# A change to a kernel

A Trainium2 kernel in raw Bass. Each change is traced through the code before it is run; then its result is given, and at the end why.

## The inputs

From the reference program:

~~~python
kernel_name = 'mk_flamingo_gated_d1_seqx_r4_f09ae3'
~~~

The reference program's inputs, by name, type and shape:

~~~text
x: float32 [8, 256, 256]
ctx_1024: float32 [8, 77, 256]
mask_BxS2_bf0: bool [8, 77]
g_xattn: float32 [1]
g_ffn: float32 [1]
L0_xattn_Wq: float32 [256, 256]
L0_xattn_bq: float32 [256]
L0_xattn_Wk: float32 [256, 256]
L0_xattn_bk: float32 [256]
L0_xattn_Wv: float32 [256, 256]
L0_xattn_bv: float32 [256]
L0_xattn_Wo: float32 [256, 256]
L0_xattn_bo: float32 [256]
L0_ffn_gate_w: float32 [8, 256]
L0_ffn_W1: float32 [8, 256, 1024]
L0_ffn_b1: float32 [8, 1024]
L0_ffn_W2: float32 [8, 1024, 256]
L0_ffn_b2: float32 [8, 256]
L0_ffn_sW1: float32 [256, 1024]
L0_ffn_sb1: float32 [1024]
L0_ffn_sW2: float32 [1024, 256]
L0_ffn_sb2: float32 [256]
~~~

## The kernel

This version passes the check below. Parts that the changes do not touch are left out, as marked.

~~~python
from contextlib import ExitStack
import concourse.bass as bass
from concourse import mybir
F32 = mybir.dt.float32
F32R = mybir.dt.float32r
BF16 = mybir.dt.bfloat16
I32 = mybir.dt.int32
U8 = mybir.dt.uint8
ALU = mybir.AluOpType
ACT = mybir.ActivationFunctionType
AX_X = mybir.AxisListType.X
P = 128
EPS = 1e-5
MASKED = -4e30
FAR = 99.0
def each(engine, first, end, body):
    if end - first == 1:
        body(first)
    elif end > first:
        with engine.Fori(first, end) as i:
            body(i)
# ... lines 22 to 32 left out
):
    B, SQ, D = x.shape
    SK = ctx.shape[1]
    H = 16
    DH = D // H
    E, _, F = W1.shape
    NT = B * SQ // P
    TB = SQ // P
    C = D // P
    FC = F // P
    HC = H // C
    CTX = B * SK
    SCALE = float(DH) ** -0.5
    HK = H * SK
    CHUNKS, NPAIR = [], 0
    for j in range(0, HK, P):
        h0, h1 = j // SK, (min(j + P, HK) - 1) // SK + 1
        CHUNKS.append((h0, h1, NPAIR, min(P, HK - j)))
# ... lines 51 to 56 stand in the diff
    NA = NT // 2
    NB = NT - NA
    NR = (TOP * NT * P + E * (P - 1)) // P
    TILES = NA + NR + NB
    R0, R1 = NA, NA + NR
    PH = E + 2
    rows = nc.dram_tensor("routed_x", (NR * P, D), F32, kind="Internal").ap()
    routed_y = nc.dram_tensor("routed_y", (NR * P, D), F32, kind="Internal").ap()
    x_v = x.rearrange("b (j p) d -> p (b j) d", p=P)
    out_v = out.rearrange("b (j p) d -> p (b j) d", p=P)
    ctx_v = ctx.rearrange("b k d -> (b k) d")
    rows_v = rows.rearrange("(t p) d -> t p d", p=P)
    y_v = routed_y.rearrange("(t p) d -> t p d", p=P)
    chunked = lambda w: w.rearrange("(c p) n -> p c n", p=P)
    W1_v = W1.rearrange("e (c p) f -> e p c f", p=P)
    W2_v = W2.rearrange("e (c p) h -> e p c h", p=P)
    with ExitStack() as stack:
        def sb(name, shape, dt=F32, where=stack):
            return where.enter_context(nc.sbuf_tensor(name, shape, dt))
        def sem(name):
            return stack.enter_context(nc.semaphore(name))
        xres = sb("xres", [P, NT, D])
# ... lines 79 to 86 left out
        ident = sb("ident", [P, P])
        ones = sb("ones", [P, P], BF16)
        before = sb("before", [P, P], BF16)
# ... lines 90 to 92 left out
        zeros = sb("zeros", [P, D])
        zeros_bf = sb("zeros_bf", [1, H * (DH + 1)], BF16)
        ones_bf = sb("ones_bf", [1, P], BF16)
        eps = sb("eps", [P, 1])
# ... lines 97 to 99 left out
        tgate = sb("tgate", [P, 2])
        logits = sb("logits", [P, NT, E])
        slot = sb("slot", [P, TOP, NT], I32)
        share = sb("share", [P, TOP, NT])
        phase_of = sb("phase_of", [1, TILES], I32)
        first_tile = sb("first_tile", [1, PH], I32)
        first_half = sb("first_half", [1, PH], I32)
# ... lines 107 to 112 left out
        wq, wo = (a(n, [P, C, D]) for n in ("wq", "wo"))
        bqT, bkT = a("bqT", [P, C]), a("bkT", [P, C])
        bv_bc, bo_bc = a("bv_bc", [P, D]), a("bo_bc", [P, D])
        gate_r = a("gate_r", [E, D])
        gateT = a("gateT", [P, C, E])
        headmask = a("headmask", [P, HC])
        mask_u8 = a("mask_u8", [1, CTX], U8)
        mask_bf = a("mask_bf", [1, CTX], BF16)
        NCT = (CTX + P - 1) // P
        front = a("front", [P, NCT * D])
        ctx_r = front[:].rearrange("p (t d) -> p t d", d=D)
        kTh = a("kTh", [P, C, CTX], F32R)
        kTl = a("kTl", [P, C, CTX], F32R)
# ... lines 126 to 132 left out
        early = spread_v[:].rearrange("p b n d -> p (b n d)")
        ctxT = early[:, 0:C * CTX].rearrange("p (c n) -> p c n", c=C)
        wk, wv = (early[:, C * CTX + n * C * D:C * CTX + (n + 1) * C * D].rearrange("p (c n) -> p c n", c=C)
                  for n in range(2))
        stats = a("stats", [P, NT, 6])
        mv = a("mv", [P, NT, 2])
        lnv = a("lnv", [P, NT])
        rstd = a("rstd", [P, NT])
        nw = a("nw", [P, 3, NT])
# ... lines 142 to 161 left out
        yrow = sb("yrow", [P, D])
# ... lines 163 to 165 left out
        tile_i = sb("tile_i", [1, TILES, PH - 1], I32)
        tile_f = sb("tile_f", [1, TILES, PH - 1])
# ... lines 168 to 177 left out
        ebase = sb("ebase", [P, E])
        starts = sb("starts", [1, PH])
        started = sb("started", [1, TILES, PH - 1])
        phase_f = sb("phase_f", [1, TILES])
        onplace = sb("onplace", [P, TOP, NT, E])
        posf = sb("posf", [P, TOP, NT])
        lead = sb("lead", [P, 2, NT])
        half = sb("half", [P, 2, NT])
        ps = stack.enter_context(nc.psum_tensor("ps", [P, 8, 512], F32))
        HG = (6, 6, 4)
        p_s12 = ps[:, 0:2, 0:HG[0] * SK].rearrange("p n (h k) -> p n h k", k=SK)
        p_s3 = ps[:, 2, 0:HG[2] * SK].rearrange("p (h k) -> p h k", k=SK)
        H12 = HG[0] + HG[1]
        score_parts = ((0, 0, 6, 0, 0), (0, 6, 8, 1, 0), (1, 0, 4, 1, 2 * SK), (1, 4, 8, 2, 0))
        part_bank = (3, 4, 3)
        spread_bank = (6, 7, 3, 4, 6, 7, 6, 6)
        p_in = ps[:, 5, 0:D]
# ... lines 195 to 213 stand in the diff
        S = {n: sem(n) for n in names}
        xrow_in = [sem(f"xrow_in{n}") for n in range(2)]
        g_in = [sem(f"g_in{j}") for j in range(NB)]
        block = stack.enter_context(nc.Block())
        def met(engine):
            engine.wait_ge(S["zero_set"], 1)
        @block.sync
        def _(sp):
            sp.dma_start(ctx_r[:, 0:NCT - 1, :],
# ... lines 223 to 238 stand in the diff
            def load_rows(i, parity, kind):
                if not isinstance(i, int) or i >= 2:
                    sp.wait_ge(S["xT_ps"], i - 1)
                if kind == "routed":
                    src = rows_v[bass.ds(i - R0, 1)].rearrange("o p d -> (o p) d")
                else:
                    src = x2[:, bass.ds(i if kind == "early" else i - NR, 1), :].rearrange("p o d -> p (o d)")
                sp.dma_start(xrow[:, parity, :], src).then_inc(xrow_in[parity], 16)
            each(sp, 0, NA, keep_x2)
# ... lines 248 to 253 stand in the diff
            in_pairs(sp, R0, R1, lambda i, parity: load_rows(i, parity, "routed"))
            sp.wait_ge(S["x2_out"], 16 * NT)
            in_pairs(sp, R1, TILES, lambda i, parity: load_rows(i, parity, "late"))
            def store_out(j):
                sp.wait_ge(S["out_ready"], TOP * j + TOP)
                sp.dma_start(out_v[:, bass.ds(2 * j, 2), :], xres[:, bass.ds(2 * j, 2), :]).then_inc(S["out_stored"], 16)
            each(sp, 0, NB - 1, store_out)
            sp.wait_ge(S["y_done"], NT)
            store_out(NB - 1)
            sp.wait_ge(S["out_stored"], 16 * NB)
            sp.wait_ge(S["rows_zeroed"], 16)
        @block.gpsimd
        def _(pool):
            def load_w1(p, src):
                pool.dma_start(stage1[:], src).then_inc(S["stage1_in"], 16)
            def load_w2(p, src):
                pool.dma_start(stage2[:], src).then_inc(S["stage2_in"], 16)
            sW1_v, sW2_v = chunked(sW1), chunked(sW2)
            pool.memset(ident[:], 0.0).then_inc(S["consts"], 1)
            pool.memset(ones[:], 1.0).then_inc(S["consts"], 1)
            pool.memset(before[:], 1.0).then_inc(S["consts"], 1)
            pool.memset(headmask[:], 1.0).then_inc(S["consts"], 1)
            pool.memset(pairmask[:], 1.0).then_inc(S["consts"], 1)
            pool.memset(earlier[:], 1.0).then_inc(S["consts"], 1)
            pool.iota(iota_i[:], pattern=[[1, E]], base=0, channel_multiplier=0).then_inc(S["consts"], 1)
            pool.wait_ge(S["consts"], 7)
            pool.affine_select(out=ident[:], in_=ident[:], compare_op=ALU.not_equal, fill=1.0, base=0,
                               pattern=[[-1, P]], channel_multiplier=1).then_inc(S["consts"], 1)
            pool.affine_select(out=before[:], in_=before[:], compare_op=ALU.is_gt, fill=0.0, base=0,
                               pattern=[[1, P]], channel_multiplier=-1).then_inc(S["consts"], 1)
            pool.affine_select(out=headmask[:], in_=headmask[:], compare_op=ALU.is_ge, fill=0.0, base=0,
                               pattern=[[-DH, HC]], channel_multiplier=1).then_inc(S["consts"], 1)
            for j, (h0, h1, pair, _) in enumerate(CHUNKS):
                m = pairmask[:, pair:pair + h1 - h0]
                ge = pool.affine_select(out=m, in_=m, compare_op=ALU.is_ge, fill=0.0, base=j * P - h0 * SK,
                                        pattern=[[-SK, h1 - h0]], channel_multiplier=1)
            ge.then_inc(S["consts"], 1)
            pool.affine_select(out=earlier[:], in_=earlier[:], compare_op=ALU.is_gt, fill=0.0, base=0,
                               pattern=[[1, E], [-1, E]], channel_multiplier=0).then_inc(S["consts"], 1)
            pool.wait_ge(S["consts"], 12)
            pool.affine_select(out=headmask[:], in_=headmask[:], compare_op=ALU.is_ge, fill=0.0, base=DH - 1,
                               pattern=[[DH, HC]], channel_multiplier=-1).then_inc(S["consts"], 1)
            for j, (h0, h1, pair, _) in enumerate(CHUNKS):
                m = pairmask[:, pair:pair + h1 - h0]
# ... lines 298 to 309 stand in the diff
                    for whole, part in ((kTh, kdh), (kTl, kdl)):
                        pool.tensor_tensor(
                            part[:, b % 2, c, :, :],
                            whole[:, c, b * SK:(b + 1) * SK].bitcast(F32).unsqueeze(1).to_broadcast([P, HC, SK]),
                            headmask[:].unsqueeze(2).to_broadcast([P, HC, SK]), ALU.mult
                        ).then_inc(S["kd_ready"], 1)
            def load_hi1(s, src):
                pool.dma_start(w1h[:, bass.ds(s, 1), :, :].rearrange("p o c f -> p (o c) f"), src
# ... lines 318 to 321 left out
            def split_w1(p, s):
# ... lines 323 to 326 left out
                pool.tensor_tensor(lo, stage1[:], hi.bitcast(F32), ALU.subtract).then_inc(S["split_w1"], 1)
                met(pool)
                pool.wait_ge(S["split_w1"], p + 1)
            def split_w2(p, s):
# ... lines 331 to 333 left out
                pool.tensor_tensor(both[:, :, D:2 * D], stage2[:], both[:, :, 0:D].bitcast(F32),
                                   ALU.subtract).then_inc(S["split_w2"], 1)
                met(pool)
                pool.wait_ge(S["split_w2"], p + 1)
            def load_b1(s, src):
                pool.dma_start(b1bc[:, bass.ds(s, 1), :].rearrange("p o f -> p (o f)"), src).then_inc(S["b1_in"], 16)
            def load_b2(s, src):
                pool.dma_start(b2bc[:, bass.ds(s, 1), :].rearrange("p o f -> p (o f)"), src).then_inc(S["b2_in"], 16)
# ... lines 342 to 353 left out
            pool.wait_ge(S["zero_set"], 1)
# ... lines 355 to 374 left out
            ready_1(1)
            key_diag(4)
            split_w2(1, 1)
            load_w2(2, expert_w2(1))
            ready_2(1)
# ... lines 380 to 386 stand in the diff
            for t in range(NT):
                for k in range(TOP):
                    pool.indirect_dma_start(
                        out=rows, out_offset=bass.IndirectOffsetOnAxis(ap=slot[:, k, t:t + 1], axis=0),
                        in_=x2[:, t, :], in_offset=None).then_inc(S["scattered"], 16)
            def phase(p, s, bias, here, ahead):
                first = pool.value_load(first_tile[0:1, bass.ds(p - 1, 1)], min_val=R0, max_val=R1)
                halves = pool.value_load(first_half[0:1, bass.ds(p - 1, 1)], min_val=2 * R0, max_val=2 * R1)
# ... lines 395 to 410 left out
            pool.wait_ge(S["tables_set"], 1)
# ... lines 412 to 415 left out
            pool.wait_ge(S["y_stored"], 16 * NR)
            for t in range(NT):
                for k in range(TOP):
# ... lines 419 to 421 left out
                    ).then_inc(g_in[t // 2], 16)
        @block.tensor
        def _(pe):
            mm = nc.tensor.matmul
            pe.wait_ge(S["consts"], 8)
            pe.wait_ge(S["ctx_in"], 32)
            for k in range(NCT):
                n = min(P, CTX - k * P)
                dst = ps[:, k, :]
                for c in range(C):
                    last = nc.tensor.transpose(dst[:, c * P:c * P + n], ctx_r[0:n, k, c * P:(c + 1) * P],
                                               ident[0:n, 0:n])
                last.then_inc(S["ctxT_ps"], 1)
# ... lines 435 to 461 stand in the diff
                    last = nc.tensor.transpose(p_x[:, c, :], xrow[:, parity, c * P:(c + 1) * P], ident[:])
                last.then_inc(S["xT_ps"], 1)
            def turn_hidden(i):
                for n in range(2):
                    pe.wait_ge(S["h_act"], 2 * i + n + 1)
                    for c in range(FC // 2):
                        last = nc.tensor.transpose(p_hT[:, n, c, :], hid[:, n, c * P:(c + 1) * P], ident[:])
                    last.then_inc(S["hT_ps"], 1)
            def up(i, p, s):
                pe.wait_ge(S["w1_ready"], p + 1)
                pe.wait_ge(S["xT_lo"], i + 1)
                for n in range(2):
                    if not isinstance(i, int) or i >= 1:
                        pe.wait_ge(S["h_add"], 2 * i - 1 + n)
                    part = lambda w, c: w[:, bass.ds(s, 1), c, n * (F // 2):(n + 1) * (F // 2)].rearrange(
# ... lines 477 to 482 left out
            def down(i, p, s):
# ... lines 484 to 487 left out
                for c in range(FC):
                    part = lambda n: w2hl[:, bass.ds(s, 1), c, 0:n].rearrange("p o f -> p (o f)")
# ... lines 490 to 504 left out
            def scores(t):
# ... lines 506 to 510 left out
                for c, h0, h1, n, col in score_parts:
                    dst = ps[:, n, col:col + (h1 - h0) * SK]
# ... lines 513 to 578 left out
            def step(t):
# ... lines 580 to 619 left out
                    queries(t + 2)
                if ok(t - 1):
                    project(t - 1)
                if known and t == NT:
# ... lines 624 to 642 stand in the diff
            each(pe, 3, NT - 2, step)
            for t in range(NT - 2, NT + 3):
                step(t)
            def places():
                pe.wait_ge(S["chosen_set"], 1)
                mm(p_place, before[:], chosen[:], start=True, stop=False)
                for u in range(NT):
                    last = mm(p_place[:, u + 1:NT + 1, :], ones[:],
                              chosen[:, u:u + 1, :].to_broadcast([P, NT - u, E]), start=False, stop=u == NT - 1)
                last.then_inc(S["rank_ps"], 1)
# ... lines 653 to 659 left out
            def tile(i, parity, now=None, last=None, between=None):
                known = isinstance(i, int)
                turn_hidden(i - 1)
                if not known or i < TILES:
                    up(i, *(now or phase_at(i)))
                if between:
                    between()
                if not known or i < TILES - 1:
                    turn_rows(i + 1, 1 - parity)
                down(i - 1, *(last or phase_at(i - 1)))
# ... lines 670 to 672 left out
            in_pairs(pe, 2, R0, lambda i, parity: tile(i, parity, (0, 0), (0, 0)))
            pe.wait_ge(S["tables_set"], 2)
            tile(R0, R0 % 2)
            in_pairs(pe, R0 + 1, TILES - 1, tile)
            tile(TILES - 1, (TILES - 1) % 2)
            tile(TILES, TILES % 2)
        @block.scalar
# ... lines 680 to 712 stand in the diff
            def queries(t):
                act.wait_ge(S["q_ps"], t + 1)
                if not isinstance(t, int) or t >= 1:
                    act.wait_ge(S["s_ps"], t)
                for c in range(C):
                    last = act.activation(qTh[:, c, :], p_in[:, c * P:(c + 1) * P], ACT.Identity, bias=bqT[:, c:c + 1])
                last.then_inc(S["q_hi"], 1)
            def exponent(t):
                act.wait_ge(S["p_sub"], t + 1)
                act.activation(front[:, 0:H * SK], front[:, 0:H * SK], ACT.Exp, scale=SCALE).then_inc(S["p_exp"], 1)
            def turned_probs(t, g):
# ... lines 724 to 727 left out
                act.activation(probT[:, j0:j1, :], ps[:, part_bank[g], 0:(j1 - j0) * P].rearrange(
                    "p (j q) -> p j q", q=P), ACT.Copy).then_inc(S["pt_sb"], 1)
            def turned_heads(t):
                act.wait_ge(S["oT_ps"], t + 1)
                act.activation(oT[:].rearrange("p c q -> p (c q)"), p_wo, ACT.Copy).then_inc(S["oT_sb"], 1)
            def rows_hi(i):
                act.wait_ge(S["xT_ps"], i + 1)
                act.activation(xTh[:], p_x, ACT.Copy).then_inc(S["xT_hi"], 1)
            def turned_x2(t):
# ... lines 737 to 739 left out
                act.activation(x2T[:].rearrange("p c q -> p (c q)"), p_in, ACT.Copy).then_inc(S["x2T_sb"], 1)
            def deviation(t):
                act.wait_ge(S["mv2_done"], t + 1)
                act.activation(lnv2[:], mv2[:, 1:2], ACT.Ln, bias=eps[:, 0:1]).then_inc(S["ln2_log"], 1)
# ... lines 744 to 746 left out
                act.activation(r2[:], lnv2[:], ACT.Exp, scale=-0.5).then_inc(S["r2_done"], 1)
# ... lines 748 to 754 left out
                act.activation(nw2[:, 3:4], nw2[:, 2:3], ACT.Copy, scale=r2[:, 0:1]).then_inc(S["nw_d"], 1)
            def step(t):
# ... lines 757 to 768 left out
                if ok(t + 2):
                    norm_in(t + 2)
                    queries(t + 2)
                if ok(t + 1):
# ... lines 773 to 781 stand in the diff
            step(1)
            each(act, 2, NT - 2, step)
            for t in range(NT - 2, NT + 2):
                step(t)
            def hidden_hi(i):
                for n in range(2):
                    act.wait_ge(S["hT_ps"], 2 * i + n + 1)
                    act.activation(hTh[:, n * (FC // 2):(n + 1) * (FC // 2), :], p_hT[:, n, :, :],
                                   ACT.Copy).then_inc(S["hT_hi"], 1)
# ... lines 791 to 794 left out
            def store_y(i):
                act.wait_ge(S["y_sum"], i + 1)
                act.dma_start(y_v[bass.ds(i - R0, 1)].rearrange("o p d -> (o p) d"), yrow[:]).then_inc(S["y_stored"], 16)
            def tile(i, store=False):
                known = isinstance(i, int)
                if not known or i >= 1:
                    hidden_hi(i - 1)
                if store:
                    store_y(i - 2)
                if not known or i < TILES:
                    gelu(i)
                if not known or i < TILES - 1:
                    rows_hi(i + 1)
            tile(0)
            tile(1)
            act.wait_ge(S["share_in"], 1)
            act.activation(lead[:, 1, :], lead[:, 0, :], ACT.Tanh, scale=0.5).then_inc(S["share_tanh"], 1)
# ... lines 812 to 817 left out
        def _(dve):
            tt, ts, stt = dve.tensor_tensor, dve.tensor_scalar, dve.scalar_tensor_tensor
            dve.memset(zeros[:], 0.0).then_inc(S["zero_set"], 1)
            dve.memset(eps[:], EPS)
            dve.memset(neg_eps[:], -0.5 * EPS)
            dve.memset(one_half[:], 1.5)
            dve.memset(vals[:], 1.0).then_inc(S["mask_set"], 1)
            dve.memset(ones_bf[:], 1.0)
            dve.memset(zeros_bf[:], 0.0)
            dve.wait_ge(S["consts"], 8)
# ... lines 828 to 869 stand in the diff
                return ap[:, bass.ds(t, 1), :].rearrange("p o d -> p (o d)")
            def norm_in(t):
                if not isinstance(t, int) or t >= 1:
                    dve.wait_ge(S["xnT_ps"], t)
                ts(xn[:], row(xres, t), row(mv, t)[:, 0:1], col(rstd, t), ALU.subtract, ALU.mult
# ... lines 875 to 881 left out
            def score_max(t):
                dve.wait_ge(S["s_ps"], t + 1)
                dve.tensor_reduce(smax[:, 0:H12].rearrange("p (n h) -> p n h", n=2), p_s12, AX_X, ALU.max)
                dve.tensor_reduce(smax[:, H12:H], p_s3, AX_X, ALU.max).then_inc(S["s_max"], 1)
            def score_sub(t):
# ... lines 887 to 892 left out
                tt(prob[:, H12:H, :], p_s3, smax[:, H12:H].unsqueeze(2).to_broadcast([P, HG[2], SK]),
                   ALU.subtract).then_inc(S["p_sub"], 1)
            def normalise(t):
# ... lines 896 to 900 left out
                tt(o_n[:].rearrange("p (h d) -> p h d", d=DH), p_o[:, :, 0:DH],
                   rsum[:].unsqueeze(2).to_broadcast([P, H, DH]), ALU.mult).then_inc(S["o_norm"], 1)
            def spread_out(q):
# ... lines 904 to 908 left out
                src = ps[:, spread_bank[q], 0:2 * wide * (DH + 1)].rearrange("p (b n d) -> p b n d", b=2, d=DH + 1)
# ... lines 910 to 915 left out
            def residual(t):
                dve.wait_ge(S["wo_ps"], t + 1)
                stt(row(xres, t), p_wo, tgate[:, 0:1], row(xres, t), ALU.mult, ALU.add).then_inc(S["x1_mid"], 1)
                dve.wait_ge(S["x1_mid"], t + 1)
                stt(row(xres, t), bo_bc[:], tgate[:, 0:1], row(xres, t), ALU.mult, ALU.add).then_inc(S["x1_done"], 1)
                met(dve)
                dve.wait_ge(S["x1_done"], t + 1)
                dve.bn_stats(st2[:], row(xres, t)).then_inc(S["st2_done"], 1)
                met(dve)
                dve.wait_ge(S["st2_done"], t + 1)
                dve.bn_aggr(mv2[:], st2[:]).then_inc(S["mv2_done"], 1)
            def rows_lo(i):
                dve.wait_ge(S["xT_hi"], i + 1)
                tt(xTl[:], p_x, xTh[:].bitcast(F32), ALU.subtract).then_inc(S["xT_lo"], 1)
            def hidden_lo(i):
                for n in range(2):
                    dve.wait_ge(S["hT_hi"], 2 * i + n + 1)
                    part = slice(n * (FC // 2), (n + 1) * (FC // 2))
                    tt(hTl[:, part, :], p_hT[:, n, :, :], hTh[:, part, :].bitcast(F32), ALU.subtract
                       ).then_inc(S["hT_lo"], 1)
            def add_b1(i, s):
                for n in range(2):
                    dve.wait_ge(S["h_ps"], 2 * i + n + 1)
                    tt(hid[:, n, :], p_h[:, n, :],
                       b1bc[:, bass.ds(s, 1), n * (F // 2):(n + 1) * (F // 2)].rearrange("p o f -> p (o f)"),
                       ALU.add).then_inc(S["h_add"], 1)
            def norm_two(t):
# ... lines 943 to 946 left out
                ts(x2row[:], row(xres, t), mv2[:, 0:1], nw2[:, 3:4], ALU.subtract, ALU.mult).then_inc(S["x2_ready"], 1)
# ... lines 948 to 950 left out
            def step(t):
# ... lines 952 to 962 left out
                if ok(t + 1):
                    score_max(t + 1)
# ... lines 965 to 967 left out
                    queries_lo(t + 2)
                if ok(t - 1):
                    residual(t - 1)
                if ok(t + 3):
# ... lines 972 to 984 stand in the diff
            for t in range(3):
                step(t)
# ... lines 987 to 993 stand in the diff
                dve.wait_ge(S["route"], n_route[0])
            bc = lambda ap: ap.unsqueeze(2).to_broadcast([P, NT, E])
            far = iota_far[:].unsqueeze(1).to_broadcast([P, NT, E])
# ... lines 997 to 1003 stand in the diff
                then(tt(rt[:], lg[:], bc(top[:, k, :]), ALU.is_equal))
                then(tt(rt[:], rt[:], far, ALU.mult))
                then(dve.tensor_reduce(pick[:, k, :], rt[:], AX_X, ALU.min))
# ... lines 1007 to 1012 stand in the diff
                dve.wait_ge(S["y_ps"], i + 1)
                tt(ysum[:], p_y[:, 0:D], row(b2bc, s), ALU.add).then_inc(S["y_mid"], 1)
                dve.wait_ge(S["y_mid"], i + 1)
# ... lines 1016 to 1021 stand in the diff
                    dve.wait_ge(S["y_sum"], i + 1)
                    if isinstance(t, int) and t == NT - 1:
                        dve.wait_ge(S["out_ready"], NT)
                    stt(row(xres, t), yrow[:], tgate[:, 1:2], row(xres, t), ALU.mult, ALU.add
                        ).then_inc(S["y_done"], 1)
            def phase_at(i):
                if isinstance(i, int) and i < R0:
                    return 0
# ... lines 1030 to 1061 stand in the diff
                then(ts(cnt_i[:, 1, :], cnt_i[:, 0, :], 7, None, ALU.logical_shift_right))
                then(ts(etiles[:], cnt_i[:, 1, :], 1.0, None, ALU.max))
                then(tt(etri[:], earlier[:], etiles[:].unsqueeze(1).to_broadcast([P, E, E]), ALU.mult))
                then(dve.tensor_reduce(ebase[:], etri[:], AX_X, ALU.add))
                then(stt(place[:], ebase[:].unsqueeze(1).to_broadcast([P, NT, E]), float(P), p_place[:, 0:NT, :],
                         ALU.mult, ALU.add))
# ... lines 1068 to 1095 stand in the diff
def kernel(**inputs):
    import numpy as np
    import concourse.bacc as bacc
    from concourse import mybir as mb
    from concourse.bass_utils import run_bass_kernel_spmd
# ... lines 1101 to 1111 left out
~~~

## The check

Each version is built for the chip and then run in the instruction-level simulator with its race detector on. The run must end, and the outputs must be finite and agree with the reference within bounds. A version can fail by a data race, a semaphore race, a deadlock, NaN or inf, wrong values, a read of memory that it has not written, or a refusal by the build. The simulator fills memory that was never written with NaN and refuses most reads of bytes that still belong to an earlier tile.

## Change 1, to the kernel above

~~~diff
--- before.py
+++ after.py
@@ -51,6 +51,7 @@
         NPAIR += h1 - h0
     NCH = len(CHUNKS)
     PARTS = ((0, 4), (4, 8), (8, NCH))
+    FIRST = 4
     SPREAD = ((0, NCH // 2), (NCH // 2, NCH))
     assert (P, TB, C, HC * DH) == (128, 2, 2, P) and MASKED * SCALE == -1e30
     TOP = 2
@@ -195,19 +196,19 @@
         p_l = ps[:, 5, 0:E]
         p_wo = ps[:, 6, 0:D]
         p_o = ps[:, 7, 0:H * (DH + 1)].rearrange("p (h d) -> p h d", d=DH + 1)
-        k_banks, v_banks = (0, 1, 2, 5), (3, 4, 6, 7)
+        k_banks, v_banks = (0, 1, 2, 7), (3, 4, 6, 7)
         p_h = ps[:, 0:2, :]
         p_hT = ps[:, 2:4, :].rearrange("p n (c q) -> p n c q", q=P)
         p_y = ps[:, 4, :]
         p_x = ps[:, 5, 0:D].rearrange("p (c q) -> p c q", q=P)
         p_place = ps[:, 7, 0:(NT + 1) * E].rearrange("p (t e) -> p t e", e=E)
-        names = """consts copies_set x_in0 x_in1 ctx_in wk_in wv_in wq_in wo_in small_in zero_set rows_zeroed gate_tanh
+        names = """consts copies_set x_in0 x_in1 ctx_in wk_in wv_in wq_in wo_in bk_in bq_in mask_in gate_w_in bv_in bo_in zero_set rows_zeroed gate_tanh
             ctxT_ps ctxT_sb kT_ps kT_sb kT_lo gates_in v_ps v_sb mask_set gT_ps gT_sb
             ln_stats ln_mv ln_log ln_rstd ln_newton far_set
             kd_ready xn_ready xnT_ps xnT_sb q_ps q_hi q_sb s_ps s_max p_sub p_exp pt_ps pt_sb pv_part v_spread_ps v_spread
             o_sum o_norm oT_ps oT_sb wo_ps x1_mid x1_done st2_done mv2_done ln2_log r2_done
             nw_a nw_b nw_c nw_d x2_ready x2_out x2T_ps x2T_sb l_ps l_sb
-            route chosen_set rank_ps share_in share_tanh tables_set slots_set scattered
+            route tiles_set chosen_set rank_ps share_in share_tanh tables_set slots_set scattered
             stage1_in stage2_in b1_in b2_in w1h_in w2h_in split_w1 split_w2 w1_ready w2_ready
             xT_ps xT_hi xT_lo h_ps h_add h_act hT_ps hT_hi hT_lo y_ps y_mid y_sum y_done y_stored
             g_mid out_ready out_stored""".split()
@@ -223,16 +224,12 @@
                          ctx_v[0:(NCT - 1) * P, :].rearrange("(t p) d -> p t d", p=P)).then_inc(S["ctx_in"], 16)
             sp.dma_start(ctx_r[0:CTX - (NCT - 1) * P, NCT - 1, :],
                          ctx_v[(NCT - 1) * P:CTX, :]).then_inc(S["ctx_in"], 16)
-            for dst, src, key in ((wk, Wk, "wk_in"), (wv, Wv, "wv_in")):
+            sp.dma_start(wk[:], chunked(Wk)).then_inc(S["wk_in"], 16)
+            sp.dma_start(xres[:, 0:FIRST, :], x_v[:, 0:FIRST, :]).then_inc(S["x_in0"], 16)
+            for dst, src, key in ((wv, Wv, "wv_in"), (wq, Wq, "wq_in")):
                 sp.dma_start(dst[:], chunked(src)).then_inc(S[key], 16)
-            sp.dma_start(xres[:, 0:4, :], x_v[:, 0:4, :]).then_inc(S["x_in0"], 16)
-            sp.dma_start(xres[:, 4:NT, :], x_v[:, 4:NT, :]).then_inc(S["x_in1"], 16)
-            for dst, src, key in ((wq, Wq, "wq_in"), (wo, Wo, "wo_in")):
-                sp.dma_start(dst[:], chunked(src)).then_inc(S[key], 16)
-            sp.wait_ge(S["x_in1"], 16)
-            sp.wait_ge(S["zero_set"], 1)
-            sp.dma_start(rows_v.rearrange("t p d -> p t d"),
-                         zeros[:].unsqueeze(1).to_broadcast([P, NR, D])).then_inc(S["rows_zeroed"], 16)
+            sp.dma_start(xres[:, FIRST:NT, :], x_v[:, FIRST:NT, :]).then_inc(S["x_in1"], 16)
+            sp.dma_start(wo[:], chunked(Wo)).then_inc(S["wo_in"], 16)
             def keep_x2(t):
                 sp.wait_ge(S["x2_ready"], t + 1)
                 sp.dma_start(x2[:, bass.ds(t, 1), :].rearrange("p o d -> p (o d)"), x2row[:]).then_inc(S["x2_out"], 16)
@@ -248,6 +245,9 @@
             sp.wait_ge(S["x2_out"], 16 * NA)
             load_rows(0, 0, "early")
             load_rows(1, 1, "early")
+            sp.wait_ge(S["zero_set"], 1)
+            sp.dma_start(rows_v.rearrange("t p d -> p t d"),
+                         zeros[:].unsqueeze(1).to_broadcast([P, NR, D])).then_inc(S["rows_zeroed"], 16)
             each(sp, NA, NT, keep_x2)
             in_pairs(sp, 2, R0, lambda i, parity: load_rows(i, parity, "early"))
             sp.wait_ge(S["scattered"], 16 * TOP * NT)
@@ -298,12 +298,15 @@
                 le = pool.affine_select(out=m, in_=m, compare_op=ALU.is_ge, fill=0.0, base=(h0 + 1) * SK - 1 - j * P,
                                         pattern=[[SK, h1 - h0]], channel_multiplier=-1)
             le.then_inc(S["consts"], 1)
+            pool.dma_start(bv_bc[:], bv.partition_broadcast(P)).then_inc(S["bv_in"], 16)
+            pool.dma_start(gate_r[:], gate_w).then_inc(S["gate_w_in"], 16)
+            pool.dma_start(bo_bc[:], bo.partition_broadcast(P)).then_inc(S["bo_in"], 16)
             pool.wait_ge(S["consts"], 14)
             pool.wait_ge(S["x_in1"], 16)
             load_w1(0, sW1_v)
             load_w2(0, sW2_v)
-            pool.wait_ge(S["kT_lo"], 2 * C)
             def key_diag(b):
+                pool.wait_ge(S["kT_lo"], C if (b + 1) * SK <= CTX // 2 else 2 * C)
                 if b >= 2:
                     pool.wait_ge(S["s_ps"], TB * (b - 1))
                 for c in range(C):
@@ -380,7 +383,7 @@
             for b in range(5, B):
                 key_diag(b)
             pool.wait_ge(S["l_sb"], NT)
-            pool.iota(tile_i[:], pattern=[[1, TILES], [0, PH - 1]], base=0, channel_multiplier=0).then_inc(S["route"], 1)
+            pool.iota(tile_i[:], pattern=[[1, TILES], [0, PH - 1]], base=0, channel_multiplier=0).then_inc(S["tiles_set"], 1)
             pool.wait_ge(S["slots_set"], 1)
             pool.wait_ge(S["rows_zeroed"], 16)
             pool.wait_ge(S["x2_out"], 16 * NT)
@@ -435,27 +438,25 @@
             pe.wait_ge(S["wk_in"], 16)
             pe.wait_ge(S["ctxT_sb"], NCT)
             HALF = CTX // 2
-            for co in range(C):
-                for n in range(2):
+            for n in range(2):
+                for co in range(C):
                     for ci in range(C):
-                        last = mm(ps[:, k_banks[2 * co + n], 0:HALF], wk[:, ci, co * P:(co + 1) * P],
+                        last = mm(ps[:, k_banks[C * n + co], 0:HALF], wk[:, ci, co * P:(co + 1) * P],
                                   ctxT[:, ci, n * HALF:(n + 1) * HALF], start=ci == 0, stop=ci == C - 1)
                     last.then_inc(S["kT_ps"], 1)
-            pe.wait_ge(S["wv_in"], 16)
-            for b in range(B):
-                dst = ps[0:SK, v_banks[b // 2], :]
-                for ci in range(C):
-                    last = mm(dst[:, (b % 2) * D:(b % 2 + 1) * D], ctxT[:, ci, b * SK:(b + 1) * SK], wv[:, ci, :],
-                              start=ci == 0, stop=ci == C - 1)
-                if b % 2:
-                    last.then_inc(S["v_ps"], 1)
-            pe.wait_ge(S["small_in"], 16 * 6)
-            pe.wait_ge(S["v_sb"], B // 2)
-            for c in range(C):
-                last = nc.tensor.transpose(ps[:, 7, c * E:(c + 1) * E], gate_r[:, c * P:(c + 1) * P],
-                                           ident[0:E, 0:E])
-            last.then_inc(S["gT_ps"], 1)
-            pe.wait_ge(S["gT_sb"], 1)
+            def values(batches):
+                for b in batches:
+                    dst = ps[0:SK, v_banks[b // 2], :]
+                    for ci in range(C):
+                        last = mm(dst[:, (b % 2) * D:(b % 2 + 1) * D], ctxT[:, ci, b * SK:(b + 1) * SK], wv[:, ci, :],
+                                  start=ci == 0, stop=ci == C - 1)
+                    if b % 2:
+                        last.then_inc(S["v_ps"], 1)
+            def turn_gate():
+                for c in range(C):
+                    last = nc.tensor.transpose(ps[:, 7, c * E:(c + 1) * E], gate_r[:, c * P:(c + 1) * P],
+                                               ident[0:E, 0:E])
+                last.then_inc(S["gT_ps"], 1)
             def turn_rows(i, parity):
                 pe.wait_ge(xrow_in[parity], 8 * (i - parity) + 16)
                 for c in range(C):
@@ -624,19 +625,26 @@
                     up(0, 0, 0)
                 if ok(t):
                     attend(t, 2)
-            pe.wait_ge(S["kT_lo"], 2 * C)
+            pe.wait_ge(S["wv_in"], 16)
+            values((0, 1))
             norm_in(0)
             pe.wait_ge(S["wq_in"], 16)
-            pe.wait_ge(S["wo_in"], 16)
             queries(0)
+            pe.wait_ge(S["kT_lo"], 2 * C)
+            values(range(2, B))
             pe.wait_ge(S["q_sb"], 1)
             norm_in(1)
             pe.wait_ge(S["mask_set"], 2)
             scores(0)
             queries(1)
+            pe.wait_ge(S["gate_w_in"], 16)
+            pe.wait_ge(S["v_sb"], B // 2)
+            turn_gate()
+            pe.wait_ge(S["gT_sb"], 1)
             pe.wait_ge(S["copies_set"], 1)
             for q in range(4):
                 spread(q)
+            pe.wait_ge(S["wo_in"], 16)
             step(0)
             step(1)
             step(2)
@@ -680,33 +688,24 @@
         def _(act):
             act.dma_start(gates[:, 0:1], g_xattn.partition_broadcast(P)).then_inc(S["gates_in"], 16)
             act.dma_start(gates[:, 1:2], g_ffn.partition_broadcast(P)).then_inc(S["gates_in"], 16)
-            for dst, src in ((bkT, bk), (bqT, bq)):
-                act.dma_start(dst[:], src.rearrange("(c p) -> p c", p=P), allow_slow_non_contiguous=True
-                              ).then_inc(S["small_in"], 16)
-            act.dma_start(mask_u8[:], mask.rearrange("b k -> (b k)").unsqueeze(0)).then_inc(S["small_in"], 16)
-            act.dma_start(gate_r[:], gate_w).then_inc(S["small_in"], 16)
-            act.dma_start(bv_bc[:], bv.partition_broadcast(P)).then_inc(S["small_in"], 16)
-            act.dma_start(bo_bc[:], bo.partition_broadcast(P)).then_inc(S["small_in"], 16)
+            by_chunk = lambda v: v.rearrange("(c p) -> p c", p=P)
+            act.dma_start(bkT[:], by_chunk(bk), allow_slow_non_contiguous=True).then_inc(S["bk_in"], 16)
             act.wait_ge(S["gates_in"], 32)
             act.activation(tgate[:], gates[:], ACT.Tanh).then_inc(S["gate_tanh"], 1)
             act.preload_act_table_set("natural_log_exp_and_others")
-            for k in range(NCT):
-                n = min(P, CTX - k * P)
-                src = ps[:, k, :]
-                act.wait_ge(S["ctxT_ps"], k + 1)
-                act.activation(ctxT[:, :, k * P:k * P + n],
-                               src[:, 0:C * P].rearrange("p (c q) -> p c q", q=P)[:, :, 0:n],
-                               ACT.Copy).then_inc(S["ctxT_sb"], 1)
-            act.wait_ge(S["small_in"], 16 * 6)
-            for co in range(C):
-                for n in range(2):
-                    act.wait_ge(S["kT_ps"], 2 * co + n + 1)
-                    act.activation(kTh[:, co, n * CTX // 2:(n + 1) * CTX // 2], ps[:, k_banks[2 * co + n], 0:CTX // 2],
-                                   ACT.Identity, bias=bkT[:, co:co + 1]).then_inc(S["kT_sb"], 1)
-            act.wait_ge(S["ln_mv"], NT)
-            act.activation(lnv[:], mv[:, :, 1], ACT.Ln, bias=eps[:, 0:1]).then_inc(S["ln_log"], 1)
-            act.wait_ge(S["ln_log"], 1)
-            act.activation(rstd[:], lnv[:], ACT.Exp, scale=-0.5).then_inc(S["ln_rstd"], 1)
+            act.dma_start(mask_u8[:], mask.rearrange("b k -> (b k)").unsqueeze(0)).then_inc(S["mask_in"], 16)
+            act.dma_start(bqT[:], by_chunk(bq), allow_slow_non_contiguous=True).then_inc(S["bq_in"], 16)
+            act.wait_ge(S["bk_in"], 16)
+            def keys_hi(m):
+                act.wait_ge(S["kT_ps"], m + 1)
+                n, co = m // C, m % C
+                act.activation(kTh[:, co, n * CTX // 2:(n + 1) * CTX // 2], ps[:, k_banks[m], 0:CTX // 2],
+                               ACT.Identity, bias=bkT[:, co:co + 1]).then_inc(S["kT_sb"], 1)
+            def deviations(part, t0, t1):
+                act.wait_ge(S["ln_mv"], t1)
+                act.activation(lnv[:, t0:t1], mv[:, t0:t1, 1], ACT.Ln, bias=eps[:, 0:1]).then_inc(S["ln_log"], 1)
+                act.wait_ge(S["ln_log"], part + 1)
+                act.activation(rstd[:, t0:t1], lnv[:, t0:t1], ACT.Exp, scale=-0.5).then_inc(S["ln_rstd"], 1)
             def norm_in(t):
                 act.wait_ge(S["xnT_ps"], t + 1)
                 act.activation(xnT[:].rearrange("p c q -> p (c q)"), p_in, ACT.Copy).then_inc(S["xnT_sb"], 1)
@@ -773,9 +772,16 @@
                     exponent(t + 1)
                 if ok(t - 1):
                     deviation(t - 1)
+            for m in range(C):
+                keys_hi(m)
+            deviations(0, 0, FIRST)
+            for m in range(C, 2 * C):
+                keys_hi(m)
             norm_in(0)
+            act.wait_ge(S["bq_in"], 16)
             queries(0)
             norm_in(1)
+            deviations(1, FIRST, NT)
             queries(1)
             exponent(0)
             step(0)
@@ -828,42 +834,44 @@
             ts(iota_far[:], iota_i[:], -FAR, None, ALU.add).then_inc(S["far_set"], 1)
             dve.tensor_copy(copies[:], ident[0:SK, 0:SK].unsqueeze(1).to_broadcast([SK, 3, SK])
                             ).then_inc(S["copies_set"], 1)
-            dve.wait_ge(S["small_in"], 16 * 6)
-            ts(mask_bf[:], mask_u8[:], MASKED, None, ALU.mult).then_inc(S["mask_set"], 1)
-            for t in range(NT):
-                if t == 0:
-                    dve.wait_ge(S["x_in0"], 16)
-                if t == 4:
-                    dve.wait_ge(S["x_in1"], 16)
-                dve.bn_stats(stats[:, t, :], xres[:, t, :]).then_inc(S["ln_stats"], 1)
-            for t in range(NT):
-                dve.wait_ge(S["ln_stats"], t + 1)
-                dve.bn_aggr(mv[:, t, :], stats[:, t, :]).then_inc(S["ln_mv"], 1)
-            for n in range(2 * C):
-                dve.wait_ge(S["kT_sb"], n + 1)
-                part = slice(n % 2 * CTX // 2, (n % 2 + 1) * CTX // 2)
-                stt(kTl[:, n // 2, part], ps[:, k_banks[n], 0:CTX // 2], bkT[:, n // 2:n // 2 + 1],
-                    kTh[:, n // 2, part].bitcast(F32), ALU.add, ALU.subtract).then_inc(S["kT_lo"], 1)
-            dve.wait_ge(S["mask_set"], 1)
-            for n in range(B // 2):
+            for k in range(NCT):
+                n = min(P, CTX - k * P)
+                dve.wait_ge(S["ctxT_ps"], k + 1)
+                dve.tensor_copy(ctxT[:, :, k * P:k * P + n],
+                                ps[:, k, 0:C * P].rearrange("p (c q) -> p c q", q=P)[:, :, 0:n]
+                                ).then_inc(S["ctxT_sb"], 1)
+            def statistics(t0, t1):
+                for t in range(t0, t1):
+                    dve.bn_stats(stats[:, t, :], xres[:, t, :]).then_inc(S["ln_stats"], 1)
+            def moments(t0, t1):
+                for t in range(t0, t1):
+                    dve.wait_ge(S["ln_stats"], t + 1)
+                    dve.bn_aggr(mv[:, t, :], stats[:, t, :]).then_inc(S["ln_mv"], 1)
+            def keys_lo(m):
+                dve.wait_ge(S["kT_sb"], m + 1)
+                n, co = m // C, m % C
+                part = slice(n * CTX // 2, (n + 1) * CTX // 2)
+                stt(kTl[:, co, part], ps[:, k_banks[m], 0:CTX // 2], bkT[:, co:co + 1],
+                    kTh[:, co, part].bitcast(F32), ALU.add, ALU.subtract).then_inc(S["kT_lo"], 1)
+            def values(n):
                 src = ps[0:SK, v_banks[n], :]
                 dve.wait_ge(S["v_ps"], n + 1)
                 tt(vals[:, 2 * n:2 * n + 2, :, 0:DH],
                    src.rearrange("k (b h d) -> k b h d", b=2, d=DH),
                    bv_bc[0:SK, :].rearrange("k (h d) -> k h d", d=DH).unsqueeze(1).to_broadcast([SK, 2, H, DH]),
                    ALU.add).then_inc(S["v_sb"], 1)
-            dve.wait_ge(S["gT_ps"], 1)
-            dve.tensor_copy(gateT[:], ps[:, 7, 0:C * E].rearrange("p (c e) -> p c e", e=E)).then_inc(S["gT_sb"], 1)
-            dve.wait_ge(S["ln_rstd"], 1)
-            tt(nw[:, 0, :], rstd[:], rstd[:], ALU.mult).then_inc(S["ln_newton"], 1)
-            dve.wait_ge(S["ln_newton"], 1)
-            stt(nw[:, 1, :], mv[:, :, 1], EPS, nw[:, 0, :], ALU.add, ALU.mult).then_inc(S["ln_newton"], 1)
-            dve.wait_ge(S["ln_newton"], 2)
-            ts(nw[:, 2, :], nw[:, 1, :], -0.5, 1.5, ALU.mult, ALU.add).then_inc(S["ln_newton"], 1)
-            dve.wait_ge(S["ln_newton"], 3)
-            tt(rstd[:], rstd[:], nw[:, 2, :], ALU.mult).then_inc(S["ln_newton"], 1)
-            dve.wait_ge(S["ln_newton"], 4)
-            dve.wait_ge(S["gate_tanh"], 1)
+            def newton(part, t0, t1):
+                dve.wait_ge(S["ln_rstd"], part + 1)
+                n = 4 * part
+                tt(nw[:, 0, t0:t1], rstd[:, t0:t1], rstd[:, t0:t1], ALU.mult).then_inc(S["ln_newton"], 1)
+                dve.wait_ge(S["ln_newton"], n + 1)
+                stt(nw[:, 1, t0:t1], mv[:, t0:t1, 1], EPS, nw[:, 0, t0:t1], ALU.add, ALU.mult
+                    ).then_inc(S["ln_newton"], 1)
+                dve.wait_ge(S["ln_newton"], n + 2)
+                ts(nw[:, 2, t0:t1], nw[:, 1, t0:t1], -0.5, 1.5, ALU.mult, ALU.add).then_inc(S["ln_newton"], 1)
+                dve.wait_ge(S["ln_newton"], n + 3)
+                tt(rstd[:, t0:t1], rstd[:, t0:t1], nw[:, 2, t0:t1], ALU.mult).then_inc(S["ln_newton"], 1)
+                dve.wait_ge(S["ln_newton"], n + 4)
             def col(ap, t):
                 return ap[:, bass.ds(t, 1)]
             def row(ap, t):
@@ -972,13 +980,38 @@
                     norm_in(t + 3)
                 if ok(t):
                     normalise(t)
+            dve.wait_ge(S["x_in0"], 16)
+            statistics(0, FIRST)
+            moments(0, FIRST)
+            for m in range(C):
+                keys_lo(m)
+            newton(0, 0, FIRST)
             norm_in(0)
+            for m in range(C, 2 * C):
+                keys_lo(m)
+            dve.wait_ge(S["mask_in"], 16)
+            ts(mask_bf[:], mask_u8[:], MASKED, None, ALU.mult).then_inc(S["mask_set"], 1)
+            dve.wait_ge(S["bv_in"], 16)
+            dve.wait_ge(S["mask_set"], 1)
+            values(0)
             queries_lo(0)
             norm_in(1)
+            values(1)
+            dve.wait_ge(S["x_in1"], 16)
+            statistics(FIRST, NT // 2)
+            values(2)
+            statistics(NT // 2, NT)
+            moments(FIRST, NT)
+            values(3)
+            score_max(0)
             queries_lo(1)
-            score_max(0)
+            dve.wait_ge(S["gT_ps"], 1)
+            dve.tensor_copy(gateT[:], ps[:, 7, 0:C * E].rearrange("p (c e) -> p c e", e=E)).then_inc(S["gT_sb"], 1)
             score_sub(0)
             norm_in(2)
+            newton(1, FIRST, NT)
+            dve.wait_ge(S["gate_tanh"], 1)
+            dve.wait_ge(S["bo_in"], 16)
             dve.wait_ge(S["consts"], 14)
             for q in range(4):
                 spread_out(q)
@@ -987,7 +1020,7 @@
             each(dve, 3, NT - 3, step)
             for t in range(NT - 3, NT + 3):
                 step(t)
-            n_route = [1]
+            n_route = [0]
             def then(instruction):
                 n_route[0] += 1
                 instruction.then_inc(S["route"], 1)
@@ -997,7 +1030,6 @@
             dve.memset(chosen[:], 0.0)
             dve.wait_ge(S["l_sb"], NT)
             dve.wait_ge(S["far_set"], 1)
-            dve.wait_ge(S["route"], 1)
             for k in range(TOP):
                 lg = (logits, lg2)[k]
                 then(dve.tensor_reduce(top[:, k, :], lg[:], AX_X, ALU.max))
@@ -1007,6 +1039,7 @@
                 then(tt(hot[:, k, :, :], far, bc(pick[:, k, :]), ALU.is_equal))
                 if k == 0:
                     then(stt(lg2[:], hot[:, 0, :, :], -1e30, logits[:], ALU.mult, ALU.add))
+                    rows_lo(1)
             tt(chosen[:, 0:NT, :], hot[:, 0, :, :], hot[:, 1, :, :], ALU.add).then_inc(S["chosen_set"], 1)
             tt(lead[:, 0, :], top[:, 0, :], top[:, 1, :], ALU.subtract).then_inc(S["share_in"], 1)
             def result(i, s, kind):
@@ -1016,6 +1049,8 @@
                 if kind == "routed":
                     if not isinstance(i, int) or i > R0:
                         dve.wait_ge(S["y_stored"], 16 * (i - R0))
+                if kind == "late" and i == R1:
+                    dve.wait_ge(S["y_stored"], 16 * NR)
                 tt(yrow[:], p_y[:, D:2 * D], ysum[:], ALU.add).then_inc(S["y_sum"], 1)
                 if kind != "routed":
                     t = i if kind == "early" else i - NR
@@ -1030,32 +1065,29 @@
                 if isinstance(i, int) and i >= R1:
                     return (PH - 1) % 2
                 return dve.value_load(phase_of[0:1, bass.ds(i, 1)], min_val=0, max_val=PH - 1) % 2
-            def combine(j, n):
-                t = 2 * j + n
-                if n == 0:
-                    dve.wait_ge(g_in[j], 16 * 2 * TOP)
-                    dve.wait_ge(S["y_done"], NA + j)
+            def combine(t):
+                dve.wait_ge(g_in[t // 2], 16 * 2 * TOP)
+                dve.wait_ge(S["y_done"], min(t + 1, NT - 1))
                 for k in range(TOP):
                     if k == 1:
                         dve.wait_ge(S["g_mid"], t + 1)
                     stt(xres[:, t, :], gath[:, t, k, :], share[:, k, t:t + 1], xres[:, t, :], ALU.mult, ALU.add
                         ).then_inc(S["g_mid"] if k == 0 else S["out_ready"], 1)
-            def tile(i, kind, now=None, last=None, j=None, between=None):
+            COMBINED = ((), (0, 1), (2, 3), (4, 5, 6), (7, 8, 9), (10, 11), (12, 13), (14, 15))
+            def tile(i, kind, now=None, last=None, combined=(), between=None):
                 known = isinstance(i, int)
                 hidden_lo(i - 1)
                 if not known or i < TILES:
                     add_b1(i, phase_at(i) if now is None else now)
+                for t in combined[1:]:
+                    combine(t - 1)
                 if not known or i < TILES - 1:
                     rows_lo(i + 1)
                 if between:
                     between()
-                if j is not None:
-                    combine(j, 0)
-                if j == NB - 1:
-                    combine(j, 1)
+                for t in combined[-1:]:
+                    combine(t)
                 result(i - 1, phase_at(i - 1) if last is None else last, kind)
-                if j is not None and j < NB - 1:
-                    combine(j, 1)
             def slots():
                 dve.wait_ge(S["rank_ps"], 1)
                 then(ts(cnt_i[:, 0, :], p_place[:, NT, :], float(P - 1), None, ALU.add))
@@ -1068,28 +1100,33 @@
                 then(tt(onplace[:], hot[:], place[:].unsqueeze(1).to_broadcast([P, TOP, NT, E]), ALU.mult))
                 then(dve.tensor_reduce(posf[:], onplace[:], AX_X, ALU.add))
                 dve.tensor_copy(slot[:], posf[:]).then_inc(S["slots_set"], 1)
-            rows_lo(1)
+            def tables():
+                dve.wait_ge(S["tiles_set"], 1)
+                then(dve.tensor_copy(tile_f[:], tile_i[:]))
+                then(dve.memset(starts[:], 0.0))
+                then(ts(starts[0:1, 1:1 + E], ebase[0:1, :], float(R0), None, ALU.add))
+                then(dve.memset(starts[0:1, 1 + E:PH], float(R1)))
+                then(ts(first_half[:], starts[:], 2.0, None, ALU.mult))
+                dve.tensor_copy(first_tile[:], starts[:]).then_inc(S["tables_set"], 1)
+                then(tt(started[:], tile_f[:], starts[0:1, 1:PH].unsqueeze(1).to_broadcast([1, TILES, PH - 1]),
+                        ALU.is_ge))
+                then(dve.tensor_reduce(phase_f[:], started[:], AX_X, ALU.add))
+                dve.tensor_copy(phase_of[:], phase_f[:]).then_inc(S["tables_set"], 1)
+            def shares():
+                dve.wait_ge(S["share_tanh"], 1)
+                for k, sign in ((0, 0.5), (1, -0.5)):
+                    then(ts(half[:, k, :], lead[:, 1, :], sign, 0.5, ALU.mult, ALU.add))
+                    then(ts(share[:, k, :], half[:, k, :], tgate[:, 1:2], None, ALU.mult))
             tile(1, "early", 0, 0, between=slots)
-            then(dve.tensor_copy(tile_f[:], tile_i[:]))
-            then(dve.memset(starts[:], 0.0))
-            then(ts(starts[0:1, 1:1 + E], ebase[0:1, :], float(R0), None, ALU.add))
-            then(dve.memset(starts[0:1, 1 + E:PH], float(R1)))
-            then(ts(first_half[:], starts[:], 2.0, None, ALU.mult))
-            dve.tensor_copy(first_tile[:], starts[:]).then_inc(S["tables_set"], 1)
-            then(tt(started[:], tile_f[:], starts[0:1, 1:PH].unsqueeze(1).to_broadcast([1, TILES, PH - 1]), ALU.is_ge))
-            then(dve.tensor_reduce(phase_f[:], started[:], AX_X, ALU.add))
-            dve.tensor_copy(phase_of[:], phase_f[:]).then_inc(S["tables_set"], 1)
-            dve.wait_ge(S["share_tanh"], 1)
-            for k, sign in ((0, 0.5), (1, -0.5)):
-                then(ts(half[:, k, :], lead[:, 1, :], sign, 0.5, ALU.mult, ALU.add))
-                then(ts(share[:, k, :], half[:, k, :], tgate[:, 1:2], None, ALU.mult))
+            tile(2, "early", 0, 0, between=tables)
+            tile(3, "early", 0, 0, between=shares)
             dve.wait_ge(S["tables_set"], 2)
-            each(dve, 2, R0, lambda i: tile(i, "early", 0, 0))
+            each(dve, 4, R0, lambda i: tile(i, "early", 0, 0))
             tile(R0, "early")
             tile(R0 + 1, "routed")
             each(dve, R0 + 2, R1 + 1, lambda i: tile(i, "routed"))
             for i in range(R1 + 1, TILES + 1):
-                tile(i, "late", j=i - R1 - 1)
+                tile(i, "late", combined=COMBINED[i - R1 - 1])
 _INS = ['x', 'ctx_1024', 'mask_BxS2_bf0', 'g_xattn', 'g_ffn', 'L0_xattn_Wq', 'L0_xattn_bq', 'L0_xattn_Wk',
         'L0_xattn_bk', 'L0_xattn_Wv', 'L0_xattn_bv', 'L0_xattn_Wo', 'L0_xattn_bo', 'L0_ffn_gate_w', 'L0_ffn_W1',
         'L0_ffn_b1', 'L0_ffn_W2', 'L0_ffn_b2', 'L0_ffn_sW1', 'L0_ffn_sb1', 'L0_ffn_sW2', 'L0_ffn_sb2']
~~~

### Trace

1. Hunks in order.
- `FIRST = 4`.
- `k_banks` goes from (0,1,2,5) to (0,1,2,7). `small_in` splits into `bk_in bq_in mask_in gate_w_in bv_in bo_in`, and `tiles_set` is new.
- sync: load order changes, and the zeroing of `rows` moves behind `load_rows(1)`.
- gpsimd: it now issues the `bv_bc`, `gate_r`, `bo_bc` DMAs. `key_diag` has its own `kT_lo` wait, and the `tile_i` iota increments `tiles_set`.
- tensor: key projection is ordered by half, and values and gate transposes become functions run later.
- scalar: context copies leave, `keys_hi` and `deviations` are split.
- vector: context copies arrive, the prologue is interleaved, `n_route` starts at 0, `rows_lo(1)` moves into routing, `combine` is per tile with `COMBINED`, a `y_stored` wait is added, and `tables` and `shares` move into tiles 2 and 3.

2. Sizes. `HG` with 512 columns gives SK <= 85, and `PARTS` reaching past chunk 8 gives SK > 64. `COMBINED` names tokens 0..15, so NT=16, B=8, NA=NB=8, C=2. SK is 77 by the input list, so NCT is 5.

3. Is `ctxT` complete and are its banks free before the keys? VectorE waits `ctxT_ps` k+1, copies bank k and increments `ctxT_sb`. TensorE waits `ctxT_sb` NCT before the key matmuls. While VectorE reads bank k, TensorE writes only k+1 upward. No PSUM collision arises, and fp32 PSUM to SBUF copying is legal on VectorE.

4. Keys: m = C*n+co is 0,1,2,3 on banks 0,1,2,7. `keys_hi(m)` waits `kT_ps` m+1 and decodes n=m//C, co=m%C. `keys_lo(m)` decodes alike and waits `kT_sb` m+1. Is bank 7 overwritten by value pair 3 too early? `values((0,1))` writes bank 3 only, and `pe.wait_ge(S["kT_lo"], 2 * C)` stands before `values(range(2, B))`. At kT_lo=4 both readers of bank 7 are finished.

5. Why bank 5 was vacated: `norm_in(0)` and `queries(0)` use `p_in` before all keys are split. Bank 5 holds no key now, and any context transpose there was drained by the NCT wait. `scores(0)` writes banks 0 to 2 after kT_lo 4.

6. `turn_gate` writes bank 7 after `v_sb` 4, so the value reads there are done. `spread(q)` uses banks 6,7,3,4 after `gT_sb`. `spread_v` shares bytes with `ctxT`, `wk` and `wv`. Those are last read by the key and value matmuls, issued earlier on TensorE, whose matmuls complete in program order, and `spread_out` follows the spread matmuls. The bytes are free.

7. `key_diag(b)` for b=0..3 reads columns below 4*SK = CTX//2, which keys m=0,1 cover, and waits 2. From b=4 it waits 4. ScalarE's `kTh` is covered through `kT_sb` into `kT_lo`.

8. Small inputs, one by one. `bkT`: ScalarE waits `bk_in`, and VectorE comes after `kT_sb`. `bqT`: `bq_in` before ScalarE `queries(0)`, with the VectorE half expected behind `q_hi` (its lines are left out). `mask_u8`: `mask_in`, then TensorE waits `mask_set` 2. `bv_bc`: `bv_in` before `values(0)`. `gate_r`: `gate_w_in`. `bo_bc`: `bo_in` before any `residual`. `wo`: `wo_in` before `step(0)`. Each has its own count of 16, so mixed completions cannot meet a wait.

9. Norm statistics. Part 0: `ln_stats` 4, `ln_mv` 4, `ln_log` 1, `ln_rstd` 1, `ln_newton` 1..4. Part 1: `x_in1`, `ln_mv` 16, `ln_log` 2, `ln_rstd` 2, `ln_newton` 5..8. Does some norm read row 4 too soon? `norm_in(0..2)` precede `newton(1)`, `norm_in(3)` is in `step(0)`, and `norm_in(4)` is in `step(1)`. All later rows follow `newton(1)`.

10. Can the prologue lock? VectorE: keys_lo 0,1; newton(0) needs ScalarE `deviations(0)`, which needs `ln_mv` 4, already given. Then norm_in(0), keys_lo 2,3, mask. `values(0)` needs `v_ps` 1, issued by TensorE before its norm_in(0). `queries_lo(0)` needs the chain xn_ready, xnT_ps, xnT_sb, q_ps, q_hi, none of which waits on later VectorE work. TensorE then issues values 1..3 and waits `q_sb` 1. VectorE norm_in(1), values(1), statistics and moments to 16, then values(3). `score_max(0)` needs `scores(0)`, which needs q_sb 1, mask_set 2 and key diagonals, all available. ScalarE `deviations(1)` needs ln_mv 16, given before score_max. `queries(1)` needs s_ps 1. TensorE waits `v_sb` 4 and `gT_sb` afterward, and VectorE reaches the gate copy after `queries_lo(1)`. The order is acyclic.

11. Zeroing: `zero_set` is waited, `zeros` is written once in the printed lines, and Pool waits `rows_zeroed` 16 before scattering. The DMAs issued around it touch `x2` and `xrow`, not `rows`. Removing the sync `x_in1` wait leaves VectorE's and Pool's own waits.

12. Route count: Pool no longer increments `route`, so `n_route=[0]` agrees, and `tables` waits `tiles_set` before reading `tile_i`. This closes the cross-engine mixture.

13. Does `rows_lo(1)` before `chosen_set` lock against `places()`? It needs `xT_hi` 2, hence TensorE `turn_rows(1)` and ScalarE `gelu(0)`. TensorE's calls for tile 1 are left out. `tile` runs `up(i)`, which waits `xT_lo` i+1=2, before `between()`. If `places` is tile 1's `between`, matching VectorE's `between=slots`, `turn_rows(1)` must already precede it. `add_b1(0)` is not printed in the routing lines, and tile starts at 1, so it belongs to the left-out step lines before routing. `xTl` is safe: `xT_ps` 2 completes after `up(0)`'s matmuls. This stays the least visible point; printed lines show no cycle.

14. `tables` in tile 2 needs `ebase` from `slots` in tile 1. `shares` in tile 3 needs `share_tanh`, which ScalarE sends after its tile(1). TensorE needs `tables_set` 2 only at tile R0=8, Pool needs 1 after scattering, and early tiles 1..8 use the fixed phase 0. No early tile depends on either.

15. Late tiles: i-R1-1 = 0..7 matches eight entries. For (0,1): `combine(0)`, then `combine(1)`. For (4,5,6): 4,5 then 6. For (14,15): 14 then 15. Every token comes once, in order, so `g_mid` t+1 fits. `y_done` on hand at entry m is 8+m: m=4 has 12 and needs 10; m=5 has 13, needs 12; m=6 has 14, needs 14; m=7 has 15, needs min(16,15)=15. `result` for token 15 waits `out_ready` 16, given by combine(15). `store_out(j)` waits 2j+2, and the last also waits y_done 16.

16. Is `yrow` overwritten while the last routed store reads it? Tile R1+1 now combines nothing, but `kind == "late" and i == R1` waits y_stored 16*NR. ScalarE issues that store in its tile R1+1, after `hidden_hi` and before `gelu`, and `store_y` itself waits only for y_sum R1. Gathers come on Pool's queue after its `phase` calls and the wait for y_stored, none of which needs later VectorE work, so tile R1+2's `combine(0)` can be met.

17. Weighing: no printed line gives a fault. The riskiest new access is bank 7 shared by key block 3, values and gate transposes, closed by `pe.wait_ge(S["kT_lo"], 2 * C)` and `pe.wait_ge(S["v_sb"], B // 2)`. The remaining doubt is the hidden place of `turn_rows(1)`. The forecast is a pass.

Verdict before the run: it passes the check (chance of passing: 84 in 100).

### Result

The version passed the check.

## Why change 1 passed

A near version failed with a data race:

~~~text
RaceCondition: Single-core race (core 0)
WRITE(yrow) without proper synchronization with prior op READ(yrow) that updates y_stored to 624, but this WRITE only waited on y_stored >= 608. The prior op is SDMA packets on HWDGE queue of Activation (qActDynamicHW) engines 0,1,2,3,4,5,6,7,8,9,10,11,12,13,14,15 (#43 on engine 0).
[cut]
~~~

From that version to this one:

~~~diff
--- before.py
+++ after.py
@@ -1050,4 +1050,6 @@
                     if not isinstance(i, int) or i > R0:
                         dve.wait_ge(S["y_stored"], 16 * (i - R0))
+                if kind == "late" and i == R1:
+                    dve.wait_ge(S["y_stored"], 16 * NR)
                 tt(yrow[:], p_y[:, D:2 * D], ysum[:], ALU.add).then_inc(S["y_sum"], 1)
                 if kind != "routed":
~~~

The easiest place to break was `yrow`. One buffer serves every tile: VectorE writes it in `result`, and ScalarE's DMA queue reads it in `store_y`. `TOP = 2`, `NT` 16 and the message's 624 = 16 * 39 give `NR` 39, `R0` 8 and `R1` 47.

The last routed result, tile 46, waits `y_stored` for 16 * 38 = 608. The store of tile 46 then raises the count to 624. The next write of `yrow` is the late result of tile 47.

In the passing kernel before the change, `combine(0, 0)` stood ahead of that write. It waited `g_in[0]`, whose gathers follow `pool.wait_ge(S["y_stored"], 16 * NR)`. The change makes the first entry of `COMBINED` empty, so that indirect order is gone. `dve.wait_ge(S["y_stored"], 16 * NR)`, under `kind == "late" and i == R1`, restores it directly.

The near version lacks exactly those two lines. Its message names the write of `yrow` that waited only for 608 against the read that updates to 624. The deciding rule comes from the message and the Trainium skill's page "DMA: Bandwidth & Descriptors": only the full completion count shows that a DMA is finished. Later late tiles issue no store, so one wait is enough.

On a chip. No chip run of this version is shown, and a pass in the simulator leaves that open.

The trace in hindsight. The forecast was right. Step 16 decided it: it saw that tile `R1+1` combines nothing and quoted the guard. Step 17 ranked bank 7 as the riskiest access instead; the near run points to `yrow`.

Step 14 is false in "early tiles 1..8 use the fixed phase 0" and "No early tile depends on either". `tile(R0, "early")` passes no `now`, so `add_b1(8)` calls `phase_at(8)`, which loads `phase_of`. `dve.wait_ge(S["tables_set"], 2)` before it keeps that read safe.

Step 13 rested on left-out lines for the place of `turn_rows(1)`, and step 8 for the low half of the queries. The pass settles both for the simulator.

To carry over. When a change moves or empties a block that held a wait, look for buffers elsewhere that were ordered only through that wait, and compare the count at the next write with the last DMA read's full count.
